# A change to a kernel

A Trainium2 kernel in raw Bass. Each change is traced through the code before it is run; then its result is given, and at the end why.

## The inputs

From the reference program:

~~~python
kernel_name = 'mk_prb_d1_jaxref_r8_0d6f52'
_drawn_inputs = setup_inputs
def setup_inputs(seed: int=0):
    np.random.seed(seed)
    _w = jnp.asarray
    def _L0_attn_setup():
        import jax, jax.numpy as jnp
        import numpy as np
        DIM_IN, DIM_K, DIM_V, N_QUERY = (128, 128, 128, 8)
        def _kaiming_uniform(key, shape):
            fan_in = shape[-2] if len(shape) > 1 else shape[-1]
            gain = 1.0 / np.sqrt(3.0)
            bound = gain * np.sqrt(3.0 / fan_in)
            return jax.random.uniform(key, shape, jnp.float32, -bound, bound)
        key = jax.random.key(seed)
        kx, kq, kk, kv, ko = jax.random.split(key, 5)
        x = jax.random.normal(kx, (4, 256, DIM_IN), dtype=jnp.float32)
        proj_q = _kaiming_uniform(kq, (N_QUERY, DIM_IN, DIM_K))
        proj_k = _kaiming_uniform(kk, (DIM_IN, DIM_K))
        proj_v = _kaiming_uniform(kv, (DIM_IN, DIM_V))
        proj_o = _kaiming_uniform(ko, (N_QUERY, DIM_IN, DIM_V))
        return {'x': x, 'proj_q': proj_q, 'proj_k': proj_k, 'proj_v': proj_v, 'proj_o': proj_o}
    _L0_attn_in = _L0_attn_setup()
    def _L0_ffn_setup():
        import jax, jax.numpy as jnp
        import numpy as np
        A, M, H = (4, 128, 128)
        E, N = (8, 512)
        key = jax.random.key(seed)
        kx, k1, k2 = jax.random.split(key, 3)
        x = jax.random.normal(kx, (A, M, H), dtype=jnp.float32)
        w1 = jax.random.normal(k1, (E, H, N), dtype=jnp.float32) * 0.02
        w2 = jax.random.normal(k2, (E, N, H), dtype=jnp.float32) * 0.02
        return {'x': x, 'w1': w1, 'w2': w2}
    _L0_ffn_in = _L0_ffn_setup()
    _d = {'L0_attn_x': _L0_attn_in['x'], 'L0_attn_proj_q': _L0_attn_in['proj_q'], 'L0_attn_proj_k': _L0_attn_in['proj_k'], 'L0_attn_proj_v': _L0_attn_in['proj_v'], 'L0_attn_proj_o': _L0_attn_in['proj_o'], 'L0_ffn_w1': _L0_ffn_in['w1'], 'L0_ffn_w2': _L0_ffn_in['w2']}
    _x0 = _d['L0_attn_x']
    _d['L0_attn_x'] = jax.random.normal(jax.random.fold_in(jax.random.key(seed), 1), (8, 1024, 128), dtype=_x0.dtype)
    del _x0
    return _d
def setup_inputs(seed=0):
    import zlib
    import numpy as np
    out = dict(_drawn_inputs(seed))
    spreads = {}
    factors = {}
    for name, (base, spread) in spreads.items():
        noise = np.random.default_rng([zlib.crc32(name.encode()), seed]).standard_normal(out[name].shape)
        drawn = base * np.exp(spread * noise) if base else spread * noise
        out[name] = jnp.asarray(drawn.astype(out[name].dtype))
    for name, factor in factors.items():
        out[name] = (out[name] * factor).astype(out[name].dtype)
    return out
~~~

## The kernel

This version passes the check below. Parts that the changes do not touch are left out, as marked.

~~~python
import math
import concourse.bass as bass
from concourse import mybir
from contextlib import ExitStack
F32, F16, U32 = mybir.dt.float32, mybir.dt.float16, mybir.dt.uint32
ALU = mybir.AluOpType
ACT = mybir.ActivationFunctionType
AX_X, AX_XY = mybir.AxisListType.X, mybir.AxisListType.XY
P = 128
EPS = 1e-5
TINY = 2.0 ** -100
EXPONENT = 0x7F800000
LOG_BOOST = math.log(16.0)
def attention_ffn(nc, x, wq, wk, wv, wo, w1, w2, out):
    B, N, D = x.shape
    H = wq.shape[0]
    E, _, M = w1.shape
    assert D == P and N == 1024 and H == 8 and M == 512
    NT = N // P
    HT = NT // 2
# ... lines 21 to 27 left out
    BANK = 512
    Q = 32
    SB = 6
    PR = 4
    RING = 12
    KEEP = 3 * NT
    AHEAD = NT + 2
    FIRST_TILES = ((0, HT), (HT, HT), (NT, AHEAD - NT))
# ... lines 36 to 38 left out
    with ctx:
        def sb(name, shape, dt):
            return ctx.enter_context(nc.sbuf_tensor(name, shape, dt))
        def pb(name, shape, dt=F32):
            return ctx.enter_context(nc.psum_tensor(name, shape, dt))
        def sem(name):
            return ctx.enter_context(nc.semaphore(name))
        xacc = sb("xacc", [P, TILES, D], F32)
        xn_hi = sb("xn_hi", [P, KEEP, D], F16)
        xn_lo = sb("xn_lo", [P, KEEP, D], F16)
        xT = sb("xT", [P, 2, KEEP * P], F16)
        xn32 = sb("xn32", [P, AHEAD, D], F32)
# ... lines 51 to 55 left out
        a_hi = sb("a_hi", [P, H, P], F16)
        a_lo = sb("a_lo", [P, H, P], F16)
        c_hi = sb("c_hi", [P, H, YW], F16)
        c_lo = sb("c_lo", [P, H, P], F16)
        c32 = sb("c32", [P, H * P], F32)
# ... lines 61 to 72 stand in the diff
        g_hi = sb("g_hi", [P, 2, BANK], F16)
        g_lo = sb("g_lo", [P, 2, BANK], F16)
        key_max = sb("key_max", [P, 2, P], F16)
        minus_max = sb("minus_max", [P, 2, Q], F16)
        max_rows = sb("max_rows", [P, 2, Q], F16)
        pr32 = sb("pr32", [P, PR, N], F32)
        pr_hi = sb("pr_hi", [P, RING, N], F16)
        pr_lo = sb("pr_lo", [P, RING, N], F16)
        t_hi = sb("t_hi", [P, BANK], F16)
        t_lo = sb("t_lo", [P, BANK], F16)
        recip = sb("recip", [P, 2, 2], F32)
        recip_last = sb("recip_last", [P, 2], F32)
        y_tmp = sb("y_tmp", [P, 2, 2, D], F32)
        ffn_tmp = sb("ffn_tmp", [P, D], F32)
        w1_sb = sb("w1_sb", [P, E, M], F32)
        w2_sb = sb("w2_sb", [P, E, MC, D], F32)
# ... lines 89 to 95 stand in the diff
        wqT = pr32[:, 2, :].rearrange("p (h d) -> p h d", h=H)
# ... lines 97 to 109 stand in the diff
        ln_stats, ln_mean, ln_var, ln_rstd, ln_xn32, ln_hi, xn_ready = (
            sem(n) for n in ("ln_stats", "ln_mean", "ln_var", "ln_rstd", "ln_xn32", "ln_hi", "xn_ready"))
        xT_ps, xT_ready = sem("xT_ps"), sem("xT_ready")
        xT_in = sem("xT_in")
        g_ps, g_hi_ready, g_lo_ready = sem("g_ps"), sem("g_hi_ready"), sem("g_lo_ready")
        high_done, keys_max, turned, max_found, rowed, bias_in = (
            sem(n) for n in ("high_done", "keys_max", "turned", "max_found", "rowed", "bias_in"))
        scores_ready, exp_done, p_hi_ready, p_lo_ready = (
            sem(n) for n in ("scores_ready", "exp_done", "p_hi_ready", "p_lo_ready"))
        pv_done, t_hi_ready, t_lo_ready = sem("pv_done"), sem("t_hi_ready"), sem("t_lo_ready")
        y_ps, y_recip, y_scaled, y_added = sem("y_ps"), sem("y_recip"), sem("y_scaled"), sem("y_added")
        last_added = sem("last_added")
        ffn_ps, ffn_scaled, ffn_added = sem("ffn_ps"), sem("ffn_scaled"), sem("ffn_added")
        w1_turned, w1_even_out, w1_odd_out, f_ps, f_copied = (
            sem(n) for n in ("w1_turned", "w1_even_out", "w1_odd_out", "f_ps", "f_copied"))
        c_scaled = sem("c_scaled")
        stored = sem("stored")
        block = ctx.enter_context(nc.Block())
        def x_hi(tile, count=1):
            return xT[:, 0, (tile % KEEP) * P:(tile % KEEP + count) * P]
        def x_lo(tile, count=1):
            return xT[:, 1, (tile % KEEP) * P:(tile % KEEP + count) * P]
        def batch_tile(k):
            return (k // (2 * H)) * NT
        def query_tile(k):
            return batch_tile(k) + (k % 2) * HT
        def head(k):
            return (k // 2) % H
        def bank(u, half):
            at = (2 * u + half) % SB
            return s_ps[:, at * BANK:(at + 1) * BANK]
        def both_banks(u):
# ... lines 142 to 151 stand in the diff
            return t_ps[:, (k % 2) * BANK:(k % 2 + 1) * BANK]
        FOLD_BANK = 1
        FOLDS = {4: 0, 5: 1}
        def turn_bank(n):
            return sum_bank(summing(n) + 1)
        def maxima_turned(u):
            if u < 4 or u % 4 == 2:
                return bank(u + 1, 0 if u < 2 else 1)[:, 0:P // 2].bitcast(F16)
            return turn_bank(u)[:, 0:P // 2].bitcast(F16)
        def ffn_tile(n):
            pair, at = divmod(n, 8)
            late = pair - (PAIRS - NT)
            if at == 4:
                tile = pair - 2 if late < 0 else PAIRS - NT - 1 + 2 * late
            elif at == 0 and late >= 0:
                tile = PAIRS - NT - 2 + 2 * late
# ... lines 168 to 170 left out
        def turned_in(tiles):
            return 32 * (tiles - NT)
        REST = range(6, 6 + (TILES - 2 * NT) // 2)
# ... lines 174 to 182 left out
        def last_head(q):
            return bank(4 * LAST + 13 + q, 1)[:, 0:P + 1]
        def projected(k):
# ... lines 186 to 196 stand in the diff
        @block.sync
        def _(sp):
            sp.dma_start(wkv[:, 0, :], wk).then_inc(kv_in, 16)
            sp.dma_start(wkv[:, 1, :], wv).then_inc(kv_in, 16)
            sp.dma_start(xacc[:, 0:HT, :], x_tiles[:, 0:HT, :]).then_inc(x_in[0], 16)
            sp.dma_start(xacc[:, HT:NT, :], x_tiles[:, HT:NT, :]).then_inc(x_in[1], 16)
            sp.dma_start(wo_sb, wo.rearrange("h d v -> d h v")).then_inc(o_in, 16)
            sp.dma_start(xacc[:, NT:AHEAD, :], x_tiles[:, NT:AHEAD, :]).then_inc(x_in[2], 16)
            sp.dma_start(w1_sb[:, :, :], w1.rearrange("e h n -> h e n")).then_inc(w1_in, 16)
            sp.dma_start(xacc[:, AHEAD:2 * NT, :], x_tiles[:, AHEAD:2 * NT, :]).then_inc(x_in[3], 16)
            sp.dma_start(w2_sb[:, :, :, :], w2.rearrange("e (c p) d -> p e c d", p=P)).then_inc(w2_in, 16)
            def bias(u):
# ... lines 209 to 215 left out
            def turn(tile, half):
                batch = tile // NT
                at = tile % KEEP
                sp.wait_ge(xn_ready, tile + 1)
                if tile > NT or half > 0:
                    sp.wait_ge(xT_in, turned_in(tile) + 16 * half)
                if tile >= KEEP:
                    sp.wait_ge(scores_ready, (batch - 2) * 8 * H)
                    sp.wait_ge(ffn_ps, tile - KEEP + 1)
                source = xn_lo if half else xn_hi
                sp.dma_start(xT[:, half, at * P:(at + 1) * P], source[:, at, :], transpose=True).then_inc(xT_in, 16)
            def store(b, half, first, count, sums, last=0):
                k = 2 * (b * H + H - 1) + half
                tile = query_tile(k) + first
                sp.wait_ge(ffn_added, query_tile(k) + HT)
                if 2 * k + sums < 2 * BLOCKS:
                    sp.wait_ge(y_added, 2 * k + sums)
                else:
                    sp.wait_ge(last_added, last)
                sp.dma_start(out_tiles[:, tile:tile + count, :], xacc[:, tile:tile + count, :]).then_inc(stored, 16)
# ... lines 236 to 254 left out
        def _(pool):
            pool.memset(ident[:, :], 0.0).then_inc(consts, 1)
# ... lines 257 to 261 left out
            pool.tensor_copy(centre[:, :], ident[:, :]).then_inc(consts, 1)
            pool.wait_ge(consts, 5)
            pool.memset(centre[0:1, :], -1.0).then_inc(consts, 1)
            pool.wait_ge(consts, 6)
            pool.memset(centre[0:1, 0:1], 0.0).then_inc(consts, 1)
            def first_rstd(g):
                first, count = FIRST_TILES[g]
                pool.wait_ge(ln_var, g + 1)
                pool.tensor_tensor(rstd[:, first:first + count], var_eps[:, first:first + count],
                                   minus_half[:, 0:count], ALU.pow).then_inc(ln_rstd, count)
            def xn_low(tile, row, tiles):
                pool.wait_ge(ln_hi, tile + tiles)
                if tile:
                    pool.wait_ge(xn_ready, tile)
                at = tile % KEEP
                pool.tensor_tensor(xn_lo[:, at:at + tiles, 1:D], xn32[:, row:row + tiles, 1:D],
                                   xn_hi[:, at:at + tiles, 1:D], ALU.subtract).then_inc(xn_ready, tiles)
# ... lines 279 to 283 left out
            def normalise_next(tile):
                pool.wait_ge(ln_rstd, tile + 1)
                pool.wait_ge(ln_hi, tile)
                pool.wait_ge(xn_ready, tile)
                slot = ln_slot(tile)
                pool.tensor_scalar(xn32[:, 0, 1:D], xacc[:, tile, 1:D], mean_var[:, slot, 0:1],
                                   rstd[:, slot:slot + 1], ALU.subtract, ALU.mult).then_inc(ln_xn32, 1)
# ... lines 291 to 294 left out
            def add_head(k, g, ffn_adds):
# ... lines 296 to 302 left out
                pool.tensor_tensor(acc, acc, y_tmp[:, g, :, :], ALU.add).then_inc(y_added, 1)
            def add_ffn(tile, head_adds):
                acc = xacc[:, tile, :]
                pool.wait_ge(y_added, head_adds)
                pool.wait_ge(ffn_scaled, tile + 1)
                pool.tensor_tensor(acc, acc, ffn_tmp[:, :], ALU.add).then_inc(ffn_added, 1)
            head_adds = ffn_adds = 0
            for n in range(UNITS + 2):
                k, at = divmod(n, 4)
                if n == 6:
                    xn_low(NT, NT, AHEAD - NT)
                if n == 9:
                    pool.wait_ge(hi_ready, 3)
                    pool.tensor_tensor(c_lo[:, :, :], c32[:, :].rearrange("p (h k) -> p h k", h=H), c_hi[:, :, 0:P],
                                       ALU.subtract).then_inc(weights_ready, 1)
# ... lines 318 to 322 left out
                if (tile := ffn_tile(n)) is not None:
# ... lines 324 to 328 left out
                if (tile := ln_tile(n // 8 - 1)) is not None:
# ... lines 330 to 337 left out
                        xn_low(tile, 0, 1)
            add_head(LAST - 1, 0, TILES)
            add_head(LAST - 1, 1, TILES)
# ... lines 341 to 347 stand in the diff
                act.wait_ge(ln_xn32, tile + tiles)
                if tile > NT:
                    act.wait_ge(ln_hi, tile)
                at = tile % KEEP
                act.activation(xn_hi[:, at:at + tiles, 1:D], xn32[:, row:row + tiles, 1:D], ACT.Copy)\
                   .then_inc(ln_hi, tiles)
# ... lines 354 to 372 stand in the diff
            def exponentials(u):
# ... lines 374 to 380 stand in the diff
                if u >= RING:
                    act.wait_ge(pv_done, (u - RING) // 4 + 1)
                act.activation(pr_hi[:, u % RING, :], pr32[:, u % PR, :], ACT.Copy).then_inc(p_hi_ready, 1)
            def t_high(k):
# ... lines 385 to 387 left out
                act.activation(t_hi[:, :], sum_bank(k), ACT.Copy).then_inc(t_hi_ready, 1)
            def t_high_last(part):
                act.wait_ge(pv_done, LAST + 1 + part)
                act.wait_ge(y_ps, 2 * LAST - 1 + min(part, 1))
# ... lines 392 to 398 stand in the diff
                if n < 4:
                    empty_w1(2 * n)
                if n == 0:
                    empty_w1(1)
                if at == 1 and k + 1 < BLOCKS:
# ... lines 404 to 418 stand in the diff
                    exponentials(n - 1)
                if at != 1 and 1 <= n <= UNITS:
                    p_high(n - 1)
                if n % 8 == 4 and (tile := ln_tile(n // 8 - 1)) is not None:
# ... lines 423 to 426 left out
        def _(pe):
# ... lines 428 to 431 left out
            def keep_going(count):
                for n in range(count):
                    pe.matmul(sum_bank(0).rearrange("p (n c) -> p n c", c=P), ident16[:, :],
                              ident16[:, :].unsqueeze(1).to_broadcast([P, 4, P]), start=True, stop=True)
            pe.wait_ge(consts, 7)
            keep_going(6)
            pe.wait_ge(kv_in, 32)
# ... lines 439 to 473 stand in the diff
                  .then_inc(amax_rowed, 1)
            def spread_amax(weight, n):
# ... lines 476 to 488 stand in the diff
                last.then_inc(w1_turned, 1)
            def project(k):
                tile = query_tile(k)
                if tile < NT:
# ... lines 493 to 498 stand in the diff
                k, j = divmod(u, 4)
                if half == 0:
                    if j == 0:
                        pe.wait_ge(g_hi_ready, k + 1)
                        if k < 2 * H:
                            pe.wait_ge(xT_ready, NT)
                        else:
                            pe.wait_ge(xT_in, turned_in(batch_tile(k) + NT))
                    if (tile := ffn_tile(u - 1)) is not None:
                        pe.wait_ge(ffn_scaled, tile + 1)
                    if u >= 3:
# ... lines 510 to 515 stand in the diff
                        pe.wait_ge(max_found, u)
                else:
                    if j == 2 and k + 1 < BLOCKS:
# ... lines 519 to 525 left out
                    if u - 2 in SPREAD:
                        pe.wait_ge(scales_a, 2 * SPREAD[u - 2] + 1)
                    if u == 1:
                        pe.wait_ge(c_copied, 2)
                dst = bank(u, half)
                keys = batch_tile(k) + half * HT
                for i in range(HT):
                    last = pe.matmul(dst[:, i * P:(i + 1) * P], x_hi(keys + i), g_hi[:, k % 2, j * P:(j + 1) * P],
                                     start=i == 0, stop=False, skip_group_check=True)
                if half == 1:
                    last.then_inc(high_done, 1)
            def low_keys(u, first=0, end=NT):
                k, j = divmod(u, 4)
                pe.wait_ge(keys_max, u + 1)
                for t in range(first, end):
                    pe.matmul(bank(u, t // HT)[:, (t % HT) * P:(t % HT + 1) * P], x_lo(batch_tile(k) + t),
                              g_hi[:, k % 2, j * P:(j + 1) * P], start=False, stop=False, skip_group_check=True)
            def low_queries(u):
# ... lines 544 to 547 left out
                for t in range(NT):
                    last = pe.matmul(bank(u, t // HT)[:, (t % HT) * P:(t % HT + 1) * P], x_hi(batch_tile(k) + t),
                                     g_lo[:, k % 2, j * P:(j + 1) * P], start=False, stop=True, skip_group_check=True)
                last.then_inc(scores_ready, 1)
            def turn_keys_max(u):
# ... lines 553 to 565 left out
                pe.transpose(maxima_turned(u), key_max[:, u % 2, :], ident16[:, :]).then_inc(turned, 1)
            def weigh(k, t, products):
# ... lines 568 to 571 left out
                if 0 in products:
                    if t == 0:
                        pe.wait_ge(p_lo_ready, 4 * k + 4)
                        if k >= 2:
# ... lines 576 to 582 stand in the diff
                if 1 in products:
                    pe.matmul(dst, xn_hi[:, tile, :], p_lo, start=False, stop=False)
                if 2 in products:
                    done = pe.matmul(dst, xn_lo[:, tile, :], p_hi, start=False, stop=t == NT - 1)
                    if t == NT - 1:
                        done.then_inc(pv_done, 1)
            def weigh_last(part, tiles):
# ... lines 590 to 596 left out
                for t in tiles:
                    tile = (batch_tile(LAST) + t) % KEEP
                    p_hi, p_lo = pr_hi[:, units, t * P:(t + 1) * P], pr_lo[:, units, t * P:(t + 1) * P]
                    pe.wait_ge(p_lo_ready, UNITS - 2 + part if part < 2 else UNITS + t // HT)
                    pe.matmul(dst, xn_hi[:, tile, :], p_hi, start=t == 0, stop=False)
                    pe.matmul(dst, xn_hi[:, tile, :], p_lo, start=False, stop=False)
                    done = pe.matmul(dst, xn_lo[:, tile, :], p_hi, start=False, stop=t == NT - 1)
                    if t == NT - 1:
                        done.then_inc(pv_done, 1)
            def fold_ffn(e):
# ... lines 607 to 610 left out
                for c in range(MC):
                    last = pe.matmul(sum_bank(FOLD_BANK)[:, 0:D], w1T[:, e, c * P:(c + 1) * P], w2_sb[:, e, c, :],
                                     start=e == 0 and c == 0, stop=e == E - 1 and c == MC - 1)
                if e == E - 1:
                    last.then_inc(f_ps, 1)
            def chunk(n, place, products=(0, 1, 2)):
# ... lines 617 to 622 left out
                if t == NT:
# ... lines 624 to 630 left out
            def head_out(k, g):
                dst = head_part(k, g)
                if k == 0 and g == 0:
                    pe.wait_ge(weights_ready, 3)
                for q in range(2):
                    last = one_head(dst[:, q * 256:q * 256 + P + 1], slice((2 * g + q) * P, (2 * g + q + 1) * P), head(k))
                last.then_inc(y_ps, 1)
            def head_last(q):
                one_head(last_head(q), slice((2 + q) * P, (3 + q) * P), head(LAST)).then_inc(y_ps, 1)
            def small_products(n):
                k, at = divmod(n, 4)
# ... lines 642 to 648 stand in the diff
                if at == 1 and k + 1 < BLOCKS:
                    project(k + 1)
                if at == 3 and 0 <= k - 2 < BLOCKS:
# ... lines 652 to 654 left out
                    head_out(k - 2, 0)
                if (tile := ffn_tile(n)) is not None:
                    pe.wait_ge(weights_ready, 4)
# ... lines 658 to 668 stand in the diff
            fold_c(0)
            for n in range(UNITS + 3):
                at = n % 4
# ... lines 672 to 678 left out
                if n == 0:
                    fold_c(1)
# ... lines 681 to 694 left out
                if at == 1:
                    if n < UNITS:
                        turn_keys_max(n)
                    if n in SPREAD:
                        row_of_amax(SPREAD[n], n)
# ... lines 700 to 730 left out
            weigh_last(2, range(HT, NT))
# ... lines 732 to 734 left out
        def _(dve):
            dve.memset(xn_hi[:, :, 0:1], 1.0).then_inc(slot_set, 1)
            dve.memset(xn_lo[:, :, 0:1], 0.0).then_inc(slot_set, 1)
            dve.memset(boost[:, :], LOG_BOOST).then_inc(slot_set, 1)
# ... lines 739 to 746 left out
            def normalise(tile, slot, row):
                dve.tensor_scalar(xn32[:, row, 1:D], xacc[:, tile, 1:D], mean_var[:, slot, 0:1],
                                  rstd[:, slot:slot + 1], ALU.subtract, ALU.mult).then_inc(ln_xn32, 1)
            def split_high(tile, row, tiles):
# ... lines 751 to 753 left out
                dve.tensor_copy(xn_hi[:, at:at + tiles, 1:D], xn32[:, row:row + tiles, 1:D]).then_inc(ln_hi, tiles)
            def find_amax(n, source):
                dve.tensor_reduce(amax[:, n:n + 1], source, AX_X, ALU.max, apply_absolute_value=True)\
                   .then_inc(amax_ready, 1)
            def reduce_amax(weight, n):
                dve.wait_ge(amax_rowed, weight + 1)
                dve.tensor_reduce(amax_one[0:1, weight:weight + 1], amax_row(n), AX_X, ALU.max).then_inc(amax_found, 1)
            def power_of_two(weight, n):
                dve.wait_ge(amax_spread, weight + 1)
                dve.tensor_scalar_max(amax_floor[:, weight:weight + 1], amax_spread_ps(n), TINY).then_inc(scales_a, 1)
                dve.wait_ge(scales_a, 2 * weight + 1)
                dve.tensor_scalar(scale[:, weight:weight + 1].bitcast(U32), amax_floor[:, weight:weight + 1].bitcast(U32),
                                  EXPONENT, None, ALU.bitwise_and).then_inc(scales_a, 1)
# ... lines 767 to 780 stand in the diff
                for t in range(first, first + count):
                    dve.bn_stats(stats[:, t, :], xacc[:, t, :]).then_inc(ln_stats, 1)
            def tile_means(g):
                first, count = FIRST_TILES[g]
                for t in range(first, first + count):
                    dve.wait_ge(ln_stats, t + 1)
                    tile_mean(t)
                dve.wait_ge(ln_mean, first + count)
                dve.tensor_scalar_add(var_eps[:, first:first + count], mean_var[:, first:first + count, 1], EPS)\
                   .then_inc(ln_var, 1)
            def normalise_first(g, begin=0, end=HT):
                first, count = FIRST_TILES[g]
                dve.wait_ge(ln_rstd, first + count)
                for t in range(first + begin, first + min(end, count)):
                    normalise(t, t, t)
            def copy_first(first):
                dve.wait_ge(xT_ps, first // HT + 1)
# ... lines 798 to 821 stand in the diff
            def g_low(k):
                dve.wait_ge(g_hi_ready, k + 1)
                dve.tensor_tensor(g_lo[:, k % 2, :], projected(k), g_hi[:, k % 2, :], ALU.subtract).then_inc(g_lo_ready, 1)
            def max_of_keys(u):
                dve.wait_ge(high_done, u + 1)
                dve.tensor_reduce(key_max[:, u % 2, :], both_banks(u).rearrange("p (t q) -> p q t", q=P),
                                  AX_X, ALU.max).then_inc(keys_max, 1)
            def find_max(u):
                dve.wait_ge(turned, u + 1)
                if u in SPREAD:
                    dve.wait_ge(amax_rowed, SPREAD[u] + 1)
                if u - 1 in SPREAD:
                    dve.wait_ge(amax_spread, SPREAD[u - 1] + 1)
# ... lines 835 to 840 left out
            def p_low_last(half):
                u = UNITS - 1
                keys = slice(half * HT * P, (half + 1) * HT * P)
                dve.wait_ge(p_hi_ready, u + 1)
                dve.wait_ge(p_lo_ready, u + half)
                dve.tensor_tensor(pr_lo[:, u % RING, keys], pr32[:, u % PR, keys], pr_hi[:, u % RING, keys], ALU.subtract)\
                   .then_inc(p_lo_ready, 1)
            def t_low_last(part):
                dve.wait_ge(t_hi_ready, LAST + 1 + part)
                dve.tensor_tensor(queries(t_lo, part), last_sum(part), queries(t_hi, part), ALU.subtract).then_inc(t_lo_ready, 1)
            def t_low(k):
                dve.wait_ge(t_hi_ready, k + 1)
                dve.tensor_tensor(t_lo[:, :], sum_bank(k), t_hi[:, :], ALU.subtract).then_inc(t_lo_ready, 1)
            def scale_head(k, g):
                count = 2 * k + g + 1
                y = head_part(k, g).rearrange("p (q c) -> p q c", c=256)
                dve.wait_ge(y_ps, count)
                dve.reciprocal(recip[:, g, :], y[:, :, P]).then_inc(y_recip, 1)
# ... lines 859 to 872 stand in the diff
                    power_of_two(SPREAD[n - 1], n - 1)
                if (tile := ffn_tile(n)) is not None:
# ... lines 875 to 878 left out
                    g_low(k + 1)
                if at == 2 and 0 <= k - 2 < BLOCKS:
                    t_low(k - 2)
# ... lines 882 to 888 stand in the diff
                    dve.wait_ge(f_ps, 1)
                    dve.tensor_copy(f32w[:, :], sum_bank(FOLD_BANK)[:, 0:D]).then_inc(f_copied, 1)
                if n == F_CENTRED:
                    dve.wait_ge(f_ps, 2)
                    dve.tensor_copy(f32w[:, :], ffn_part(n)).then_inc(f_copied, 1)
            def before_bias(n):
                pair, at = divmod(n, 8)
                if at == 0 and (tile := ln_tile(pair)) is not None:
                    if pair == 0:
                        dve.wait_ge(x_in[3], 16)
                    if tile == 2 * NT:
                        dve.wait_ge(x_in[4], 16 * len(REST))
                    dve.bn_stats(stats[:, ln_slot(tile), :], xacc[:, tile, :]).then_inc(ln_stats, 1)
                if at == 1 and (tile := ln_tile(pair)) is not None:
# ... lines 903 to 906 left out
                if at == 3 and (tile := ln_tile(pair)) is not None:
                    dve.wait_ge(ln_mean, tile + 1)
                    slot = ln_slot(tile)
                    dve.tensor_scalar_add(var_eps[:, slot:slot + 1], mean_var[:, slot, 1:2], EPS).then_inc(ln_var, 1)
# ... lines 911 to 925 stand in the diff
                if n < UNITS:
                    max_of_keys(n)
                if n == 5:
                    normalise_first(2)
                    split_high(NT, NT, AHEAD - NT)
                first = n % 4 == 0 and n > 0
                if first:
# ... lines 933 to 935 left out
                if not first:
# ... lines 937 to 943 left out
            def add_last(q):
                acc = xacc[:, query_tile(LAST) + 2 + q, :]
                y = last_head(q)
# ... lines 947 to 953 stand in the diff
                dve.scalar_tensor_tensor(out=acc, in0=y[:, 0:D], scalar=recip_last[:, q:q + 1], in1=acc,
                                         op0=ALU.mult, op1=ALU.add).then_inc(last_added, 1)
            t_low_last(0)
# ... lines 957 to 978 left out
~~~

## The check

Each version is built for the chip and then run in the instruction-level simulator with its race detector on. The run must end, and the outputs must be finite and agree with the reference within bounds. A version can fail by a data race, a semaphore race, a deadlock, NaN or inf, wrong values, a read of memory that it has not written, or a refusal by the build. The simulator fills memory that was never written with NaN and refuses most reads of bytes that still belong to an earlier tile.

## Change 1, to the kernel above

~~~diff
--- before.py
+++ after.py
@@ -61,12 +61,12 @@
         f32w = sb("f32w", [P, D], F32)
         f_hi = sb("f_hi", [P, D], F16)
         f_lo = sb("f_lo", [P, D], F16)
-        amax = sb("amax", [P, 3], F32)
-        amax_one = sb("amax_one", [1, 3], F32)
+        amax = sb("amax", [P, 4], F32)
+        amax_one = sb("amax_one", [1, 4], F32)
         ones_row = sb("ones_row", [1, P], F32)
-        amax_floor = sb("amax_floor", [P, 3], F32)
-        scale = sb("scale", [P, 3], F32)
-        inv_scale = sb("inv_scale", [P, 3], F32)
+        amax_floor = sb("amax_floor", [P, 4], F32)
+        scale = sb("scale", [P, 4], F32)
+        inv_scale = sb("inv_scale", [P, 4], F32)
         ident = sb("ident", [P, P], F32)
         ident16 = sb("ident16", [P, P], F16)
         centre = sb("centre", [P, P], F32)
@@ -89,7 +89,7 @@
         w1T = sb("w1T", [P, E, M], F32)
         wkv = sb("wkv", [P, 2, P], F32)
         wkvT = sb("wkvT", [P, 2 * P], F32)
-        wq_first = sb("wq_first", [P, H], F32)
+        a32 = sb("a32", [P, H - 1, P], F32)
         boost = sb("boost", [P, 1], F32)
         wq_sb = pr32[:, 0, :].rearrange("p (h k) -> p h k", h=H)
         wo_sb = pr32[:, 1, :].rearrange("p (h k) -> p h k", h=H)
@@ -97,13 +97,13 @@
         woT = pr32[:, 3, :]
         s_ps = pb("s_ps", [P, SB * BANK])
         t_ps = pb("t_ps", [P, 2 * BANK])
-        q_in, o_in, kv_in = sem("q_in"), sem("o_in"), sem("kv_in")
+        q_in, q_rest_in, o_in, kv_in = sem("q_in"), sem("q_rest_in"), sem("o_in"), sem("kv_in")
         x_in = [sem("x_in%d" % n) for n in range(5)]
         w1_in, w2_in = sem("w1_in"), sem("w2_in")
         consts, slot_set = sem("consts"), sem("slot_set")
         transposed, evacuated, kv_ready, folded, c_copied = (
             sem(n) for n in ("transposed", "evacuated", "kv_ready", "folded", "c_copied"))
-        wq_first_ready = sem("wq_first_ready")
+        a_copied = sem("a_copied")
         amax_ready, amax_rowed, amax_found, amax_spread, scales_a, scales, hi_ready, weights_ready = (
             sem(n) for n in ("amax_ready", "amax_rowed", "amax_found", "amax_spread", "scales_a", "scales", "hi_ready",
                              "weights_ready"))
@@ -142,10 +142,12 @@
             at = (2 * u) % SB
             return s_ps[:, at * BANK:(at + 2) * BANK]
         a_ps = s_ps[:, 4 * BANK:6 * BANK]
+        a_first = t_ps[:, BANK:BANK + P]
+        wq_first = s_ps[:, 2 * BANK:2 * BANK + P]
         def c_ps(half):
             return s_ps[:, (2 + half) * BANK:(3 + half) * BANK]
         def first_turned(first):
-            return (t_ps[:, BANK:2 * BANK] if first == 0 else s_ps[:, 3 * BANK:4 * BANK]).bitcast(F16)
+            return (s_ps[:, BANK:2 * BANK] if first == 0 else s_ps[:, 0:BANK]).bitcast(F16)
         def summing(n):
             return (n + 1) // 4 - 2
         def sum_bank(k):
@@ -186,11 +188,14 @@
             return bank(4 * (k - 1) + 2, 1) if k >= 1 else sum_bank(0)
         def head_part(k, g):
             return bank(4 * k + 12 + g, 1)
-        SPREAD = {5: 1, 9: 2}
+        A_FIRST, A_REST, C_ALL, F_ALL = range(4)
+        SPREAD = {1: A_REST, 5: C_ALL, 9: F_ALL}
         def amax_row(n):
-            return bank(0, 0)[0:1, 0:P] if n is None else turn_bank(n)[0:1, P:2 * P]
+            if n is None:
+                return bank(0, 0)[0:1, 0:P]
+            return (bank(2, 0) if n == 1 else turn_bank(n))[0:1, P:2 * P]
         def amax_spread_ps(n):
-            return bank(0, 1)[:, 0:1] if n is None else bank(n + 2, 1)[:, P:P + 1]
+            return bank(0, 0)[:, P:P + 1] if n is None else bank(n + 2, 1)[:, P:P + 1]
         def ffn_part(n):
             return bank(n + 1, 0)[:, 0:D]
         F_CENTRED = 7
@@ -341,7 +346,8 @@
             add_head(LAST, 0, TILES)
         @block.scalar
         def _(act):
-            act.dma_start(wq_sb, wq.rearrange("h d k -> d h k")).then_inc(q_in, 16)
+            act.dma_start(wq_sb[:, 0:1, :], wq[0:1].rearrange("h d k -> d h k")).then_inc(q_in, 16)
+            act.dma_start(wq_sb[:, 1:H, :], wq[1:H].rearrange("h d k -> d h k")).then_inc(q_rest_in, 16)
             act.wait_ge(consts, 3)
             act.activation(ident16[:, :], ident[:, :], ACT.Copy).then_inc(consts, 1)
             def split_high(tile, row, tiles):
@@ -354,19 +360,24 @@
             def empty_w1(e):
                 act.wait_ge(w1_turned, e + 1)
                 act.activation(w1T[:, e, :], sum_bank(e), ACT.Copy).then_inc(w1_odd_out if e % 2 else w1_even_out, 1)
-            def high_of_a(first, count):
-                heads = a_ps.rearrange("p (h k) -> p h k", h=H)[:, first:first + count, :]
-                act.activation(a_hi[:, first:first + count, :], heads, ACT.Copy, scale=inv_scale[:, 0:1])\
-                   .then_inc(hi_ready, 1)
             def empty_c(half):
-                act.wait_ge(folded, half + 2)
+                act.wait_ge(folded, half + 3)
                 act.activation(c32[:, half * BANK:(half + 1) * BANK], c_ps(half), ACT.Copy).then_inc(c_copied, 1)
+            act.wait_ge(transposed, 1)
+            act.activation(wkvT[:, :], t_ps[:, 0:2 * P], ACT.Copy).then_inc(kv_ready, 1)
+            act.wait_ge(transposed, 2)
+            act.activation(wqT[:, 0, :], wq_first, ACT.Copy).then_inc(evacuated, 1)
+            act.wait_ge(transposed, 3)
+            act.activation(wqT[:, 1:H, :], s_ps[:, P:N].rearrange("p (h d) -> p h d", h=H - 1), ACT.Copy)\
+               .then_inc(evacuated, 1)
             split_high(0, 0, HT)
+            act.wait_ge(scales, A_FIRST + 1)
+            act.activation(a_hi[:, 0, :], a_first, ACT.Copy, scale=inv_scale[:, A_FIRST:A_FIRST + 1]).then_inc(hi_ready, 1)
             split_high(HT, HT, HT)
-            act.wait_ge(scales, 1)
-            high_of_a(0, 1)
-            act.wait_ge(transposed, 3)
+            act.wait_ge(transposed, 4)
             act.activation(woT, s_ps[:, N:2 * N], ACT.Copy).then_inc(evacuated, 1)
+            act.wait_ge(folded, 2)
+            act.activation(a32[:, :, :], a_ps[:, P:N].rearrange("p (h k) -> p h k", h=H - 1), ACT.Copy).then_inc(a_copied, 1)
             def g_high(k):
                 act.wait_ge(g_ps, k + 1)
                 act.activation(g_hi[:, k % 2, :], projected(k), ACT.Copy).then_inc(g_hi_ready, 1)
@@ -374,7 +385,8 @@
                 act.wait_ge(scores_ready, u + 1)
                 if u >= PR:
                     act.wait_ge(p_lo_ready, u - PR + 1)
-                act.activation(pr32[:, u % PR, :], both_banks(u), ACT.Exp, bias=boost[:, 0:1], scale=scale[:, 0:1])\
+                a = A_FIRST if head(u // 4) == 0 else A_REST
+                act.activation(pr32[:, u % PR, :], both_banks(u), ACT.Exp, bias=boost[:, 0:1], scale=scale[:, a:a + 1])\
                    .then_inc(exp_done, 1)
             def p_high(u):
                 act.wait_ge(exp_done, u + 1)
@@ -392,7 +404,6 @@
                 act.activation(queries(t_hi, part), last_sum(part), ACT.Copy).then_inc(t_hi_ready, 1)
             g_high(0)
             empty_c(0)
-            high_of_a(1, H - 1)
             empty_c(1)
             for n in range(UNITS + 3):
                 k, at = divmod(n, 4)
@@ -404,15 +415,19 @@
                     g_high(k + 1)
                 if at == 2 and 0 <= k - 2 < BLOCKS:
                     t_high(k - 2)
+                if n == 3:
+                    act.wait_ge(scales, A_REST + 1)
+                    act.activation(a_hi[:, 1:H, :], a32[:, :, :], ACT.Copy, scale=inv_scale[:, A_REST:A_REST + 1])\
+                       .then_inc(hi_ready, 1)
                 if n == 7:
-                    act.wait_ge(scales, 2)
-                    act.activation(c32[:, :], c32[:, :], ACT.Copy, scale=inv_scale[:, 1:2]).then_inc(c_scaled, 1)
+                    act.wait_ge(scales, C_ALL + 1)
+                    act.activation(c32[:, :], c32[:, :], ACT.Copy, scale=inv_scale[:, C_ALL:C_ALL + 1]).then_inc(c_scaled, 1)
                 if n == 9:
                     act.wait_ge(c_scaled, 1)
                     act.activation(c_hi[:, :, 0:P], c32[:, :].rearrange("p (h k) -> p h k", h=H), ACT.Copy).then_inc(hi_ready, 1)
                 if n == 13:
-                    act.wait_ge(scales, 3)
-                    act.activation(f_hi[:, :], f32w[:, :], ACT.Copy, scale=inv_scale[:, 2:3]).then_inc(hi_ready, 1)
+                    act.wait_ge(scales, F_ALL + 1)
+                    act.activation(f_hi[:, :], f32w[:, :], ACT.Copy, scale=inv_scale[:, F_ALL:F_ALL + 1]).then_inc(hi_ready, 1)
                 if at == 2 and 2 <= n <= UNITS + 1:
                     p_high(n - 2)
                 if 1 <= n <= UNITS:
@@ -439,35 +454,16 @@
             for n in range(2):
                 last = pe.matmul(t_ps[:, n * P:(n + 1) * P], wkv[:, n, :], centre[:, :], start=True, stop=True)
             last.then_inc(transposed, 1)
-            pe.wait_ge(q_in, 16)
-            for h in range(H):
-                last = pe.transpose(s_ps[:, h * P:(h + 1) * P], wq_sb[:, h, :], ident[:, :])
-            last.then_inc(transposed, 1)
-            pe.wait_ge(kv_ready, 1)
-            keep_going(5)
-            pe.wait_ge(evacuated, 1)
-            for h in range(H):
-                last = pe.matmul(a_ps[:, h * P:(h + 1) * P], wqT[:, h, :], wkvT[:, 0:P], start=True, stop=True)
-            last.then_inc(folded, 1)
-            pe.wait_ge(o_in, 16)
-            for h in range(H):
-                last = pe.transpose(s_ps[:, N + h * P:N + (h + 1) * P], wo_sb[:, h, :], ident[:, :])
-            last.then_inc(transposed, 1)
-            def fold_c(half):
-                pe.wait_ge(evacuated, 2)
-                if half == 1:
-                    pe.wait_ge(xT_ready, NT)
-                pe.matmul(c_ps(half), wkvT[:, P:2 * P], woT[:, half * BANK:(half + 1) * BANK], start=True, stop=True)\
-                  .then_inc(folded, 1)
-            def turn_tiles(first):
-                pe.wait_ge(xn_ready, first + HT)
-                if first:
-                    pe.wait_ge(evacuated, 2)
-                for t in range(first, first + HT):
-                    at = (t - first) * 2 * P
-                    pe.transpose(first_turned(first)[:, at:at + P], xn_hi[:, t, :], ident16[:, :])
-                    last = pe.transpose(first_turned(first)[:, at + P:at + 2 * P], xn_lo[:, t, :], ident16[:, :])
-                last.then_inc(xT_ps, 1)
+            def centre_wq(first, end):
+                for h in range(first, end):
+                    last = pe.matmul(s_ps[:, h * P:(h + 1) * P] if h else wq_first, wq_sb[:, h, :], centre[:, :],
+                                     start=True, stop=True)
+                return last
+            def fold_a(first, end):
+                for h in range(first, end):
+                    last = pe.matmul(a_ps[:, h * P:(h + 1) * P] if h else a_first, wqT[:, h, :], wkvT[:, 0:P],
+                                     start=True, stop=True)
+                last.then_inc(folded, 1)
             def row_of_amax(weight, n):
                 pe.wait_ge(amax_ready, weight + 1)
                 pe.matmul(amax_row(n), amax[:, weight:weight + 1], ident[:, :], start=True, stop=True)\
@@ -476,13 +472,39 @@
                 pe.wait_ge(amax_found, weight + 1)
                 pe.matmul(amax_spread_ps(n), ones_row[0:1, :], amax_one[0:1, weight:weight + 1], start=True, stop=True)\
                   .then_inc(amax_spread, 1)
+            pe.wait_ge(q_in, 16)
+            centre_wq(0, 1).then_inc(transposed, 1)
+            pe.wait_ge(q_rest_in, 16)
+            centre_wq(1, 4)
+            pe.wait_ge(kv_ready, 1)
+            pe.wait_ge(evacuated, 1)
+            fold_a(0, 1)
+            centre_wq(4, H).then_inc(transposed, 1)
+            keep_going(2)
+            pe.wait_ge(evacuated, 2)
+            row_of_amax(A_FIRST, None)
+            fold_a(1, H)
+            spread_amax(A_FIRST, None)
+            pe.wait_ge(o_in, 16)
+            for h in range(H):
+                last = pe.transpose(s_ps[:, N + h * P:N + (h + 1) * P], wo_sb[:, h, :], ident[:, :])
+            last.then_inc(transposed, 1)
+            def fold_c(half):
+                pe.wait_ge(evacuated, 3)
+                pe.matmul(c_ps(half), wkvT[:, P:2 * P], woT[:, half * BANK:(half + 1) * BANK], start=True, stop=True)\
+                  .then_inc(folded, 1)
+            def turn_tiles(first):
+                pe.wait_ge(xn_ready, first + HT)
+                for t in range(first, first + HT):
+                    at = (t - first) * 2 * P
+                    pe.transpose(first_turned(first)[:, at:at + P], xn_hi[:, t, :], ident16[:, :])
+                    last = pe.transpose(first_turned(first)[:, at + P:at + 2 * P], xn_lo[:, t, :], ident16[:, :])
+                last.then_inc(xT_ps, 1)
             def turn_w1(e):
                 if e == 0:
                     pe.wait_ge(w1_in, 16)
                     pe.wait_ge(g_lo_ready, 1)
-                elif e == 1:
-                    pe.wait_ge(xT_ready, NT)
-                else:
+                elif e >= 2:
                     pe.wait_ge(w1_odd_out if e % 2 else w1_even_out, e // 2)
                 for c in range(MC):
                     last = pe.transpose(sum_bank(e)[:, c * P:(c + 1) * P], w1_sb[:, e, c * P:(c + 1) * P], ident[:, :])
@@ -493,6 +515,8 @@
                     pe.wait_ge(xT_ready, tile + HT)
                 else:
                     pe.wait_ge(xT_in, turned_in(tile + HT))
+                if k == 2:
+                    pe.wait_ge(weights_ready, 2)
                 three_pass(projected(k), a_hi[:, head(k), :], a_lo[:, head(k), :], x_hi(tile, HT), x_lo(tile, HT))\
                     .then_inc(g_ps, 1)
             def high_pass(u, half):
@@ -510,6 +534,8 @@
                         pe.wait_ge(exp_done, u - 2)
                     if u == 1:
                         pe.wait_ge(c_copied, 1)
+                    if u == 2:
+                        pe.wait_ge(amax_found, A_REST + 1)
                     if u == F_CENTRED + 1:
                         pe.wait_ge(f_copied, 2)
                     if u in (1, 2):
@@ -576,7 +602,7 @@
                             pe.wait_ge(t_lo_ready, k - 1)
                         pe.wait_ge(max_found, min(4 * k + 6, UNITS))
                         if k < 2:
-                            pe.wait_ge(amax_found, k + 2)
+                            pe.wait_ge(amax_found, (C_ALL, F_ALL)[k] + 1)
                         if k == 1:
                             pe.wait_ge(f_copied, 1)
                     pe.matmul(dst, xn_hi[:, tile, :], p_hi, start=t == 0, stop=False)
@@ -642,7 +668,7 @@
                 if 2 <= n <= UNITS + 1 and at != 2:
                     pe.wait_ge(exp_done, n - 1)
                 if n == 1:
-                    pe.wait_ge(weights_ready, 2)
+                    pe.wait_ge(a_copied, 1)
                 if n == F_CENTRED:
                     pe.wait_ge(f_copied, 1)
                     pe.matmul(ffn_part(n), centre[:, :], f32w[:, :], start=True, stop=True).then_inc(f_ps, 1)
@@ -658,11 +684,8 @@
                     three_pass(ffn_part(n), x_hi(tile), x_lo(tile), f_hi[:, :], f_lo[:, :]).then_inc(ffn_ps, 1)
                 if at == 0 and 0 <= k - 3 < BLOCKS:
                     head_out(k - 3, 1)
-            keep_going(8)
-            row_of_amax(0, None)
             turn_tiles(0)
-            spread_amax(0, None)
-            keep_going(5)
+            keep_going(3)
             pe.wait_ge(weights_ready, 1)
             project(0)
             turn_tiles(HT)
@@ -767,14 +790,6 @@
                 dve.wait_ge(scales_a, 2 * weight + 2)
                 dve.reciprocal(inv_scale[:, weight:weight + 1], scale[:, weight:weight + 1]).then_inc(scales, 1)
                 dve.wait_ge(scales, weight + 1)
-            def low_of_a(first, count):
-                heads = a_ps.rearrange("p (h k) -> p h k", h=H)[:, first:first + count, :]
-                dve.wait_ge(hi_ready, 1 if first == 0 else 2)
-                dve.scalar_tensor_tensor(out=a_lo[:, first:first + count, :], in0=heads, scalar=inv_scale[:, 0:1],
-                                         in1=a_hi[:, first:first + count, :], op0=ALU.mult, op1=ALU.subtract)\
-                   .then_inc(weights_ready, 1)
-            dve.wait_ge(transposed, 1)
-            dve.tensor_copy(wkvT[:, :], t_ps[:, 0:2 * P]).then_inc(kv_ready, 1)
             def tile_stats(g):
                 first, count = FIRST_TILES[g]
                 dve.wait_ge(x_in[g], 16)
@@ -798,24 +813,20 @@
                 dve.tensor_copy(xT[:, :, first * P:(first + HT) * P].rearrange("p k (t c) -> p k t c", c=P),
                                 first_turned(first).rearrange("p (t k c) -> p k t c", k=2, c=P)).then_inc(xT_ready, HT)
             tile_stats(0)
-            wq_turned = s_ps[:, 0:N].rearrange("p (h d) -> p h d", h=H)
-            dve.wait_ge(transposed, 2)
-            dve.tensor_copy(wq_first[:, :], wq_turned[:, :, 0]).then_inc(wq_first_ready, 1)
-            dve.wait_ge(wq_first_ready, 1)
-            dve.tensor_tensor(wqT, wq_turned, wq_first[:, :].unsqueeze(2).to_broadcast([P, H, P]), ALU.subtract)\
-               .then_inc(evacuated, 1)
             tile_means(0)
             tile_stats(1)
             tile_means(1)
+            dve.wait_ge(folded, 1)
+            find_amax(A_FIRST, a_first)
             normalise_first(0)
-            dve.wait_ge(folded, 1)
-            find_amax(0, a_ps)
+            reduce_amax(A_FIRST, None)
             normalise_first(1, 0, 2)
-            reduce_amax(0, None)
+            power_of_two(A_FIRST, None)
             normalise_first(1, 2, 4)
-            power_of_two(0, None)
+            dve.wait_ge(hi_ready, 1)
+            dve.scalar_tensor_tensor(out=a_lo[:, 0, :], in0=a_first, scalar=inv_scale[:, A_FIRST:A_FIRST + 1],
+                                     in1=a_hi[:, 0, :], op0=ALU.mult, op1=ALU.subtract).then_inc(weights_ready, 1)
             copy_first(0)
-            low_of_a(0, 1)
             tile_stats(2)
             tile_means(2)
             copy_first(HT)
@@ -859,14 +870,14 @@
                 if count > 2:
                     dve.wait_ge(y_added, count - 2)
                 dve.wait_ge(y_recip, count)
-                dve.scalar_tensor_tensor(out=y_tmp[:, g, :, :], in0=y[:, :, 0:D], scalar=scale[:, 1:2],
+                dve.scalar_tensor_tensor(out=y_tmp[:, g, :, :], in0=y[:, :, 0:D], scalar=scale[:, C_ALL:C_ALL + 1],
                                          in1=recip[:, g, :].unsqueeze(2).to_broadcast([P, 2, D]),
                                          op0=ALU.mult, op1=ALU.mult).then_inc(y_scaled, 1)
             def scale_ffn(n, tile):
                 dve.wait_ge(ffn_ps, tile + 1)
                 if tile >= 1:
                     dve.wait_ge(ffn_added, tile)
-                dve.tensor_scalar(ffn_tmp[:, :], ffn_part(n), scale[:, 2:3], None, ALU.mult).then_inc(ffn_scaled, 1)
+                dve.tensor_scalar(ffn_tmp[:, :], ffn_part(n), scale[:, F_ALL:F_ALL + 1], None, ALU.mult).then_inc(ffn_scaled, 1)
             def between_maxima(n):
                 k, at = divmod(n, 4)
                 if n - 1 in SPREAD:
@@ -882,7 +893,8 @@
                 if at == 3 and 0 <= k - 2 < BLOCKS:
                     scale_head(k - 2, 0)
                 if n == 0:
-                    low_of_a(1, H - 1)
+                    dve.wait_ge(a_copied, 1)
+                    find_amax(A_REST, a32[:, :, :].rearrange("p h k -> p (h k)"))
                 if n in SPREAD:
                     reduce_amax(SPREAD[n], n)
                 if n == 6:
@@ -911,15 +923,19 @@
                 if 1 <= n < 4:
                     dve.wait_ge(w1_turned, 2 * n + 2)
                     dve.tensor_copy(w1T[:, 2 * n + 1, :], sum_bank(1)).then_inc(w1_odd_out, 1)
+                if n == 3:
+                    dve.wait_ge(hi_ready, 2)
+                    dve.scalar_tensor_tensor(out=a_lo[:, 1:H, :], in0=a32[:, :, :], scalar=inv_scale[:, A_REST:A_REST + 1],
+                                             in1=a_hi[:, 1:H, :], op0=ALU.mult, op1=ALU.subtract).then_inc(weights_ready, 1)
                 if n == 4:
                     dve.wait_ge(c_copied, 2)
-                    find_amax(1, c32[:, :])
+                    find_amax(C_ALL, c32[:, :])
                 if n == 8:
                     dve.wait_ge(f_copied, 2)
-                    find_amax(2, f32w[:, :])
+                    find_amax(F_ALL, f32w[:, :])
                 if n == 17:
                     dve.wait_ge(hi_ready, 4)
-                    dve.scalar_tensor_tensor(out=f_lo[:, :], in0=f32w[:, :], scalar=inv_scale[:, 2:3], in1=f_hi[:, :],
+                    dve.scalar_tensor_tensor(out=f_lo[:, :], in0=f32w[:, :], scalar=inv_scale[:, F_ALL:F_ALL + 1], in1=f_hi[:, :],
                                              op0=ALU.mult, op1=ALU.subtract).then_inc(weights_ready, 1)
             g_low(0)
             for n in range(UNITS + 1):
@@ -947,7 +963,7 @@
                 dve.wait_ge(y_ps, 2 * BLOCKS + q)
                 dve.reciprocal(recip[:, 1, q:q + 1], y[:, P:P + 1]).then_inc(y_recip, 1)
                 dve.wait_ge(y_recip, 2 * BLOCKS + 2 * q)
-                dve.tensor_scalar(recip_last[:, q:q + 1], recip[:, 1, q:q + 1], scale[:, 1:2], None, ALU.mult).then_inc(y_recip, 1)
+                dve.tensor_scalar(recip_last[:, q:q + 1], recip[:, 1, q:q + 1], scale[:, C_ALL:C_ALL + 1], None, ALU.mult).then_inc(y_recip, 1)
                 dve.wait_ge(y_recip, 2 * BLOCKS + 2 * q + 1)
                 dve.wait_ge(ffn_added, TILES)
                 dve.wait_ge(y_added, 2 * BLOCKS - 4)
~~~

### Trace

**Step 1. Hunks in order.**
- amax, amax_one, amax_floor, scale and inv_scale grow from 3 to 4 columns. `wq_first` in SBUF goes and `a32` [P, 7, P] F32 comes.
- Semaphores: `q_rest_in` is new and `a_copied` replaces `wq_first_ready`.
- PSUM names: `a_first` is t_ps bank 1 (T1), `wq_first` is s_ps bank 2, `first_turned` moves to s banks 1 and 0.
- SPREAD gains 1: A_REST. `amax_row(1)` is bank(2, 0), and the None spread moves to bank 0.
- ACT: wq comes in two DMAs. ACT empties wkvT and wqT, makes a_hi head 0, and copies a32. The other heads' a_hi comes at n == 3.
- PE: `centre_wq`, a split `fold_a`, an early amax chain, and fewer waits in `turn_tiles`, `fold_c` and `turn_w1(1)`. New waits stand in `project(2)`, `high_pass(2, 0)` and n == 1.
- DVE: a new prologue order, find_amax(A_REST) at n == 0, and a_lo for the rest at n == 3. Scale indices are renamed.

**Step 2. Is the centring the same value?** The old code had wq[d,k] − wq[0,k]. The new one is `pe.matmul(..., wq_sb[:, h, :], centre[:, :])`, which is lhsT.T @ rhs. `centre` is the identity with row 0 at −1 and [0,0] at 0. For d' ≥ 1 that gives wq[d',k] − wq[0,k], and for d' = 0 it gives 0. The values agree. `pe.wait_ge(consts, 7)` precedes and covers the last memset of centre.

**Step 3. PE prologue by bank.**
- wkv goes to T0 (transposed 1), and ACT reads T0 (kv_ready 1).
- Head 0 goes to bank 2 (transposed 2), and ACT reads it (evacuated 1).
- Heads 1 to 3 go to bank 0 columns 128:512.
- After kv_ready 1 and evacuated 1, fold_a(0,1) writes T1 (folded 1).
- Heads 4 to 7 go to bank 1 (transposed 3), and ACT then reads s_ps[:, 128:1024].
- keep_going(2) writes T0, whose reader ended at kv_ready.
- `pe.wait_ge(evacuated, 2)` stands before the amax row in bank 0. fold_a(1,8) uses banks 4 and 5 (folded 2).
- The spread into bank 0 waits amax_found 1, so DVE's row read is over.
- wo goes to banks 2 and 3. The wq_first read of bank 2 closed at evacuated 1.

No bank here is shared in time.

**Step 4. May turn_tiles(HT) write bank 0 while DVE reads the spread maximum there?** `power_of_two(A_FIRST, None)` reads bank 0 and waits on its own scales_a and scales, and a_lo then raises weights_ready to 1. PE passes `pe.wait_ge(weights_ready, 1)` before turn_tiles(HT). Bank 1 in turn_tiles(0) is free since evacuated 2. The score tiles of unit 0 reuse banks 0 and 1 only after `pe.wait_ge(xT_ready, NT)`, and copy_first raises that.

**Step 5. The removed waits.** turn_w1(1) writes T1, where a_first lay. Its readers are DVE find_amax, ACT a_hi (scales 1) and DVE a_lo (hi_ready 1). They form a chain ending in weights_ready 1, which PE has passed. ACT and DVE never read T1 together. fold_c(1) writes bank 3, which no longer holds turned tiles; its only reader is the woT copy, and evacuated 3 covers it. empty_c waits folded half + 3, that is 3 and 4, matching two fold_a increments and then fold_c.

**Step 6. Does the prologue wait in a circle?** DVE's find_amax needs folded 1, which needs ACT's evacuated 1 and no DVE work. normalise_first(0) needs only Pool. reduce needs amax_rowed 1 from PE, which needs evacuated 2. power_of_two needs spread, after fold_a. ACT's `split_high(0, 0, HT)` needs ln_xn32 4, issued before DVE's reduce; ACT then waits scales 1, and DVE waits hi_ready 1 afterwards. ACT's second split needs ln_xn32 8, issued before that DVE wait. PE's turn_tiles(0) needs xn_ready 4. No cycle appears.

**Step 7. Banks 4 and 5 after the change.** The only reader is now the a32 copy. project(1) writes bank(2,1) = 5 after `pe.wait_ge(a_copied, 1)`. turn_keys_max(1) writes bank(2,0) = 4. keys_max 2 comes after DVE's n == 0 work, which itself waits a_copied, so the order holds even apart from PE's wait.

**Step 8. The new row at n == 1.** row_of_amax(1, 1) writes bank 4, columns 128:256, the bank of maxima_turned(1) in columns 0:64. Could DVE read the turned maxima during the write? find_max(1) holds `dve.wait_ge(amax_rowed, SPREAD[u] + 1)`, that is 2. The row needs amax_ready 2, raised by find_amax(A_REST) at n == 0. The matmul's start flag clears written bits, not data, by the Trainium skill's PSUM page, and nothing accumulates there. high_pass(2, 0) overwrites bank 4 after max_found 2 and `pe.wait_ge(amax_found, A_REST + 1)` = 2. Both readers are closed.

Could that new wait block DVE short of its reduce? g_low(1) needs project(1) in small_products(1). high_pass(u, 0) waits ffn_scaled of ffn_tile(u − 1), so small_products(1) lies earlier in the queue. It does not block.

**Step 9. The spread at n == 2.** It goes to bank(3,1) = bank 1 column 128, beside maxima_turned(2) = bank(3,1). Units 5 and 9 have the same form: bank(n+2,1), and u % 4 == 2. find_max(2) waits amax_spread 2. high_pass(3, 1) waits `scales_a, 2 * SPREAD[u - 2] + 1` = 3: two increments for A_FIRST, then the floor of A_REST. The wait on exp_done 1 before the turn into bank 1 lies in left-out lines of turn_keys_max, and the place of the spread lies in left-out lines too.

**Step 10. Counts.** hi_ready: 1, 2 (n == 3), 3 (n == 9), 4 (n == 13), all ACT. weights_ready: DVE 1, DVE 2, Pool 3, DVE 4. Can Pool's increment meet project(2)'s wait for 2? Pool needs hi_ready 3 from ACT n == 9. ACT reaches it after exponentials(7), which needs p_lo_ready 4. The scores for units 6 and 7 also rest on DVE maxima later than n == 3, so Pool follows. scales run 1, 2, 3, 4 in SPREAD order, and the renamed waits are indices plus one.

**Step 11. When are heads 1 to 7 first read?** head(k) = (k//2) % 8, so k = 0 and 1 are head 0 and k = 2 is head 1, projected at n = 5. `if k == 2: pe.wait_ge(weights_ready, 2)` covers a_hi and a_lo. exponentials picks A_FIRST for head 0, also at k = 16 in the next batch, as `head(u // 4) == 0` says. ACT had waited scales 2 at n == 3, before unit 8 (k = 2).

DVE's hi_ready 2 at n == 3 needs ACT past empty_w1(6) and scales 2 (DVE n == 2). Neither needs DVE's later work.

**Step 12. Space and operands.** The printed buffers add to about 207,500 bytes with a32's 3,584, taking YW near 130. The limit is about 208 KiB. Only small statistics buffers seem unseen, leaving about 5 KB. ACT reading PSUM into SBUF is legal, a32 is SBUF, and Pool touches no new PSUM. The wq halves have separate semaphores, each waited at 16.

**Step 13. Weighing.** The riskiest new access is the amax row in bank 4 beside the turned maxima of unit 1. find_max's amax_rowed wait and high_pass(2, 0)'s amax_found wait close it. What stays open is the unseen order around turn_keys_max(2) and the spread, plus the unseen buffers. The forecast is a pass.

Verdict before the run: it passes the check (chance of passing: 81 in 100).

### Result

The version passed the check. It also gave the right result on a Trainium2 chip.

## Why change 1 passed

A near version failed with a semaphore race:

~~~text
SemaphoreRace: PE (I-8962) waits for semaphore $100 q_in >= 16, which can be met by Activation (I-5044) (incremented it to 16) and also by Activation (I-5045) (incremented it to 32): on hardware the wait may pass after either.
~~~

From that version to this one (the hunks that bear on the fault; 9 others are left out):

~~~diff
--- before.py
+++ after.py
@@ -98,5 +98,5 @@
         s_ps = pb("s_ps", [P, SB * BANK])
         t_ps = pb("t_ps", [P, 2 * BANK])
-        q_in, o_in, kv_in = sem("q_in"), sem("o_in"), sem("kv_in")
+        q_in, q_rest_in, o_in, kv_in = sem("q_in"), sem("q_rest_in"), sem("o_in"), sem("kv_in")
         x_in = [sem("x_in%d" % n) for n in range(5)]
         w1_in, w2_in = sem("w1_in"), sem("w2_in")
@@ -346,5 +348,5 @@
         def _(act):
             act.dma_start(wq_sb[:, 0:1, :], wq[0:1].rearrange("h d k -> d h k")).then_inc(q_in, 16)
-            act.dma_start(wq_sb[:, 1:H, :], wq[1:H].rearrange("h d k -> d h k")).then_inc(q_in, 16)
+            act.dma_start(wq_sb[:, 1:H, :], wq[1:H].rearrange("h d k -> d h k")).then_inc(q_rest_in, 16)
             act.wait_ge(consts, 3)
             act.activation(ident16[:, :], ident[:, :], ACT.Copy).then_inc(consts, 1)
@@ -471,5 +475,5 @@
             pe.wait_ge(q_in, 16)
             centre_wq(0, 1).then_inc(transposed, 1)
-            pe.wait_ge(q_in, 32)
+            pe.wait_ge(q_rest_in, 16)
             centre_wq(1, 4)
             pe.wait_ge(kv_ready, 1)
~~~

Change 1 splits the load of wq: head 0 is centred as soon as its own DMA has landed, while heads 1 to 7 may still be moving. The first new read is `centre_wq(0, 1)`. It is safe because `pe.wait_ge(q_in, 16)` waits on a semaphore that only the `wq[0:1]` DMA raises. The other DMA raises `q_rest_in`, waited at 16 before `centre_wq(1, 4)`.

The near version put both DMAs on `q_in`. The message says `q_in >= 16` "can be met by Activation (I-5044)" and also by I-5045. These are likely the two `act.dma_start` lines, and I-8962 likely the wait before `centre_wq(0, 1)`. The message adds that "on hardware the wait may pass after either". The Trainium skill's DMA page gives the rule behind it: completion is not FIFO, and with two DMAs in flight on one semaphore, the later one's engine increments can fill the count before the first has landed. A wait for 32 would be sound; the wait for 16 was not.

The near diff has 9 other hunks, which are not printed. The near run stopped at the semaphore, so it shows nothing about the bank moves of change 1. In the passing code the early bank uses are ordered by `evacuated` 1 and 2, `amax_found` 1 and `weights_ready` 1. The same version gave the right result on the chip.

The trace in hindsight. The forecast was right. Step 12 holds the deciding point in one sentence: "The wq halves have separate semaphores, each waited at 16." It does not give the rule that makes this necessary.

Steps 3 to 5 close the reused banks 0, 1, 2 and T1 correctly, and step 8 closes bank 4. The sum of about 207,500 bytes recounts exactly, with YW at 130.

Step 8 rested on a guess: it takes the place of `small_products(1)` from the `ffn_tile(u - 1)` wait, while the loop that orders them is left out. Steps 9 and 12 name left-out lines. The pass settles the open doubts on the order around `turn_keys_max(2)` and on space for this build.

To carry over. When one DMA is split so that its first part can be used early, check that no other part can raise the early wait's semaphore before that part has landed: with both parts in flight on one semaphore, a wait for 16 does not show that the first has landed.
